# A change to a kernel

A Trainium2 kernel in Tile. Each change is traced through the code before it is run; then its result is given, and at the end why.

## The inputs

From the reference program:

~~~python
kernel_name = 'mk_adaln_d1_jaxref_r8_81eb31'
~~~

The reference program's inputs, by name, type and shape:

~~~text
L0_attn_x: float32 [32, 256, 128]
L0_attn_Wq: float32 [128, 128]
L0_attn_Wk: float32 [128, 128]
L0_attn_Wv: float32 [128, 256]
L0_attn_Wg: float32 [128, 256]
L0_attn_gk_w1: float32 [128, 16]
L0_attn_gk_w2: float32 [16, 128]
L0_attn_gk_b2: float32 [128]
L0_attn_g_norm_w: float32 [64]
L0_attn_Wo: float32 [256, 128]
L0_ffn_norm1_w: float32 [128]
L0_ffn_norm2_w: float32 [128]
L0_ffn_Wq: float32 [128, 128]
L0_ffn_Wdkv: float32 [64, 128]
L0_ffn_Wuk: float32 [128, 64]
L0_ffn_Wuv: float32 [128, 64]
L0_ffn_Wo: float32 [128, 128]
L0_ffn_ln_g: float32 [64]
L0_ffn_ln_b: float32 [64]
L0_ffn_gate_w: float32 [4, 128]
L0_ffn_gate_b: float32 [4]
L0_ffn_W1: float32 [4, 512, 128]
L0_ffn_b1: float32 [4, 512]
L0_ffn_W2: float32 [4, 128, 512]
L0_ffn_b2: float32 [4, 128]
L0_c: float32 [32, 128]
L0_wmod: float32 [128, 768]
~~~

## The kernel

This version passes the check below. Parts that the changes do not touch are left out, as marked.

~~~python
import sys
from contextlib import ExitStack, contextmanager
import concourse.bass as bass
import concourse.tile as tile
from concourse import mybir
from concourse._compat import with_exitstack
F32 = mybir.dt.float32
BF16 = mybir.dt.bfloat16
U32 = mybir.dt.uint32
AF = mybir.ActivationFunctionType
ALU = mybir.AluOpType
AX = mybir.AxisListType
PSUM = bass.MemoryType.PSUM
P = 128
L = 256
GH, GDK, GDV = 4, 32, 64
CH = 64
MID = 64
AH, AD = 16, 8
NE, FF = 4, 512
FC = FF // P
LAT = 64
NEG = -(2.0 ** 120)
T = 2 * L
NT = T // P
GROUPS = (3, 3, 3, 3, 2)
DENSE = 2
GT = max(GROUPS) * NT
NBLK = max(GROUPS) * NT + NE - 1
WROW = FF + FC * P + FC + P
ENGINES = ("PE", "DVE", "ACT", "POOL", "SP")
class Held:
    def __init__(self, kind, name, look, key):
        self.kind, self.name, self.look, self.key = kind, name, look, key
        self.reads, self.writes, self.left, self.real = [], [], 0, None
class View:
    def __init__(self, held, ap, steps=()):
        self.held, self.ap, self.steps = held, ap, steps
    def _then(self, f):
        return View(self.held, f(self.ap), self.steps + (f,))
    def __getitem__(self, k):
        return self._then(lambda a: a[k])
    def rearrange(self, *args, **kw):
        return self._then(lambda a: a.rearrange(*args, **kw))
    def unsqueeze(self, at):
        return self._then(lambda a: a.unsqueeze(at))
    def to_broadcast(self, shape):
        return self._then(lambda a: a.to_broadcast(shape))
    def bitcast(self, dt):
        return self._then(lambda a: a.bitcast(dt))
    @property
    def shape(self):
        return self.ap.shape
    def now(self):
        ap = self.held.real
        for f in self.steps:
            ap = f(ap)
        return ap
    def box(self):
        if self.held.whole:
            return None
        (row, n), *free = self.ap.ap
        size = 2 if self.ap.dtype == BF16 else 4
        p = self.ap.start_partition()
        lo = self.ap.offset - p * row
        return p, p + n, lo * size, (lo + sum(s * (k - 1) for s, k in free) + 1) * size
def meet(a, b):
    return a is None or b is None or (a[0] < b[1] and b[0] < a[1] and a[2] < b[3] and b[2] < a[3])
class Op:
    def __init__(self, key):
        self.key, self.ways, self.deps, self.helds, self.after = key, [], set(), [], []
        self.soon, self.apart, self.behind = False, 0, None
class Hand:
    def __init__(self, plan, engine, real):
        self.plan, self.engine, self.real = plan, engine, real
    def __getattr__(self, name):
        def call(*args, **kw):
            f = sys._getframe(1)
            self.plan.record(self.engine, getattr(self.real, name), name, args, kw, f.f_lineno)
        return call
class Plan:
    def __init__(self, nc, tc, kinds):
        self.nc, self.tc, self.kinds = nc, tc, kinds
        self.ops, self.key, self.step = [], 0.0, 0.0
        self.joined = self.choice = None
        self.soon, self.apart = False, 0
        self.also = [], []
        self.tensor = Hand(self, "PE", nc.tensor)
        self.vector = Hand(self, "DVE", nc.vector)
        self.scalar = Hand(self, "ACT", nc.scalar)
        self.gpsimd = Hand(self, "POOL", nc.gpsimd)
        self.sync = Hand(self, "SP", nc.sync)
    WAIT = {"PE": 300, "DVE": 300, "ACT": 300, "POOL": 0, "SP": 0}
    GAIN = 1.0
    TURN = 400
    def at(self, start, span, ops):
        self.key, self.step = start, span / ops
    def held(self, kind, name, look, whole=False):
        h = Held(kind, name, look, self.key)
        h.whole = whole
        return h
    def fixed(self, ap):
        h = Held(None, None, ap, self.key)
        h.whole, h.real = False, ap
        return View(h, ap)
    def token(self):
        h = Held(None, None, None, self.key)
        h.whole = True
        return View(h, None)
    @contextmanager
    def with_tokens(self, reads=(), writes=()):
        self.also = reads, writes
        yield
        self.also = [], []
    def tile(self, kind, shape, name, dt=F32):
        pool, full, slots, spare, whole, look = self.kinds[kind]
        view = View(self.held(kind, name, look, whole), look)
        if dt != F32:
            view = view.bitcast(dt)
        n = 1
        for k in shape[1:]:
            n *= k
        flat = view[0 : shape[0], 0:n]
        if len(shape) == 2:
            return flat
        names = "abcd"[: len(shape) - 1]
        return flat.rearrange(
            f"p ({' '.join(names)}) -> p {' '.join(names)}",
            **{c: k for c, k in zip(names[1:], shape[2:])},
        )
    def record(self, engine, call, name, args, kw, line, reads=None, writes=None, ns=None, land=0):
# ... lines 132 to 163 left out
    def port(self, engine, name, writes, reads):
        if engine == "POOL":
            return name not in ("memset", "iota", "dma_start")
        if engine != "DVE":
            return False
        def inside(v):
            return v.held.kind not in ("ps", "sc") and v.ap is not None
        tensors = [v for v in reads if inside(v) and v.ap.free_size() > 1]
        fast = name in ("tensor_scalar", "tensor_copy") and all(map(inside, (*writes, *reads)))
        return fast or (len(tensors) > 1 and name not in ("bn_stats", "bn_aggr"))
# ... lines 174 to 186 left out
            return 190 + n * {"affine_select": 0.9, "tensor_scalar": 5.2}.get(name, 2.1), 0
# ... lines 188 to 194 left out
        per = 1.94 if name == "tensor_tensor_scan" else 1.05
        return 150 + n * per + 60 * (pointers + (name == "stream_shuffle")), 0
    def new(self):
        op = Op(self.key)
        op.soon, op.apart = self.soon, self.apart
        self.key += self.step
        self.ops.append(op)
        return op
    @contextmanager
    def together(self, ns=None):
        op = self.joined = self.new()
        op.add = ns is None
        yield
        self.joined = None
        if ns is not None:
            op.ways[0][1] = ns
    @contextmanager
    def either(self):
        self.choice = self.new()
        yield
        self.choice = None
    def run(self, window):
# ... lines 217 to 231 left out
        for op in ops:
            for h in op.helds:
                if h.kind and h not in placed:
                    placed.add(h)
                    h.key, h.taken = op.key, False
                    queue[h.kind].append(h)
        for q in queue.values():
# ... lines 239 to 244 left out
        while len(order) < len(ops):
# ... lines 246 to 249 left out
            for op in ready:
# ... lines 251 to 257 left out
                for kind, hs in need.items():
                    fr = free[kind]
                    spare = self.kinds[kind][3]
                    if len(fr) < len(hs):
                        ok = False
                        break
                    if len(fr) - len(hs) < spare:
# ... lines 265 to 267 left out
                        if max(h.key for h in hs) > q[oldest[kind]].key + 1e-9 and len(hs) == 1:
                            ok = False
                            break
                    slot = max(slot, sorted(fr)[len(hs) - 1] + 60)
# ... lines 272 to 274 left out
                for way in op.ways:
# ... lines 276 to 279 left out
                    if op.apart:
                        t = max(t, last + op.apart)
                    for d in op.deps:
                        alike = d.engine == e and (e == "PE" or not d.land)
# ... lines 284 to 304 left out
            if op.apart:
                last = t
            op.way = way
            order.append(op)
            done.add(op)
            ready.remove(op)
            for h in op.helds:
# ... lines 312 to 325 left out
    def stuck(self, ready, free, queue):
        return "no instruction can go on: " + str([(op.key, op.ways[0][2][0][3]) for op in ready])
    def emit(self):
        def now(x):
            return x.now() if isinstance(x, View) else x
        for op in self.order:
            for call, args, kw, line in op.way[2]:
                for h in op.helds:
                    if h.kind and h.real is None:
                        pool, full, *_ = self.kinds[h.kind]
                        h.real = pool.tile(list(full), F32, tag=h.kind, name=h.name)
                with self.nc.source_location(__file__, line):
                    op.made = call(*(now(x) for x in args), **{k: now(x) for k, x in kw.items()})
            if op.behind is not None and op.behind not in op.deps:
                self.tc.add_manual_dep(
                    op.made.ins, op.behind.made.ins.name,
                    mybir.DependencyInfo(mybir.DependencyClass.Sync, mybir.DependencyReason.SCHED_ONLY),
                )
def bc(ap, at, n):
    out = ap.unsqueeze(at)
    shape = list(out.shape)
    shape[at] = n
    return out.to_broadcast(shape)
@with_exitstack
def adaln_block(ctx: ExitStack, tc: tile.TileContext, d, out):
    nc = tc.nc
    x_d = d["x"]
    B = x_d.shape[0]
    NSTEP = B // 2
    const = ctx.enter_context(tc.tile_pool(name="const", bufs=1))
    dram = ctx.enter_context(tc.tile_pool(name="dram", bufs=1, space=bass.MemoryType.DRAM))
    with tc.tile_pool(name="looks", bufs=1) as looks:
        look = looks.tile([P, 2048], F32, name="look")
    kinds = {}
    for kind, n, slots, spare in (
        ("wide", 2048, 8, 1), ("mid", 512, 34, 4), ("half", 256, 12, 3), ("small", 128, 12, 1),
        ("tiny", 64, 24, 2), ("w", WROW, 3, 0), ("sc", 2048, 1, 0), ("ps", 512, 4, 1),
    ):
        space = {"space": PSUM} if kind in ("sc", "ps") else {}
        pool = ctx.enter_context(tc.tile_pool(name="p_" + kind, bufs=slots, **space))
        kinds[kind] = (pool, [P, n], slots, spare, bool(space), look[:, 0:n])
    R = Plan(nc, tc, kinds)
    nc.scalar.preload_act_table_set("natural_log_exp_and_others")
    def keep(shape, name, dt=F32):
        return R.fixed(const.tile(list(shape), dt, name=name)[:])
    def load(name, shape, eng, key):
        R.at(key, 0.0, 1)
        t = keep(shape, "w_" + name)
        eng.dma_start(t, d[name])
        return t
    state = {}
    wmod = R.tile("wide", [P, 6 * P], "wmod")
    cT = load("cT", [P, B], R.sync, -9.0)
    R.at(-8.9, 0.02, 1)
    R.scalar.dma_start(wmod[:, 0 : 2 * P], d["wmod"][:, 0 : 2 * P])
    cs = keep([P, 1028], "w_consts")
    ident, bd, tri = cs[:, 0:128], cs[:, 128:384], cs[:, 384:512]
    cos, sin, jm = cs[:, 512:768], cs[:, 768:1024], cs[:, 1024:1028]
    for at, end, src, key, eng in (
        (0, 128, 0, -8.8, R.gpsimd), (128, 512, 512, -7.0, R.gpsimd), (512, 1028, 1408, -4.0, R.sync)
    ):
        R.at(key, 0.0, 1)
        eng.dma_start(cs[:, at:end], d["consts"][:, src : src + end - at])
    gk1T = load("gk1T", [16, P], R.sync, -8.0)
    gk2 = load("gk2", [16, P], R.scalar, -8.0)
    a_wkv = load("a_wkv", [P, P + L], R.scalar, -7.9)
    gkc = keep([P, 2], "gkc")
    R.at(-7.8, 0.001, 1)
    R.sync.dma_start(gkc[:, 0:1], d["gkb"].rearrange("o p -> p o"))
    R.vector.tensor_scalar(gkc[:, 1:2], gkc[:, 0:1], -1.0, None, ALU.mult)
    a_wg = load("a_wg", [P, L], R.gpsimd, -7.7)
    a_wq = load("a_wq", [P, P], R.scalar, -7.6)
    cols = load("cols", [P, 21], R.sync, -7.5)
    gnw, n1w, n2w = cols[:, 0:1], cols[:, 1:2], cols[:, 2:3]
    lncol = keep([P, 2], "lncol")
    R.at(-4.6, 0.01, 1)
    for k in range(2):
        R.gpsimd.dma_start(lncol[k * LAT : (k + 1) * LAT, :], d["cols"][0:LAT, 3:5])
    lng, lnb = lncol[:, 0:1], lncol[:, 1:2]
    R.at(-6.0, 0.01, 1)
    R.scalar.dma_start(wmod[:, 2 * P : 6 * P], d["wmod"][:, 2 * P : 6 * P])
    a_wo = load("a_wo", [P, 2, P], R.gpsimd, -5.0)
    f_wd = load("f_wd", [P, LAT], R.gpsimd, -4.5)
    f_wq = keep([P, P], "w_f_wq")
    R.at(-4.4, 0.01, 1)
    R.gpsimd.dma_start(f_wq, d["f_wq"][:, 0, :])
    f_wk, f_wv = keep([P, P], "w_f_wk"), keep([P, P], "w_f_wv")
    R.at(-4.3, 0.01, 1)
    for k in range(2):
        R.gpsimd.dma_start(f_wk[k * LAT : (k + 1) * LAT, :], d["f_wk"][:, k, :])
        R.gpsimd.dma_start(f_wv[k * LAT : (k + 1) * LAT, :], d["f_wv"])
    gw = load("gw", [P, NE], R.gpsimd, -3.0)
    R.at(-3.0, 0.0, 1)
    gbb = keep([P, NE], "gbb")
    R.gpsimd.dma_start(gbb, d["gb"].partition_broadcast(P))
    R.at(-2.5, 0.001, 1)
    f_wo = keep([P, 2, P], "f_wo")
    R.gpsimd.memset(f_wo, 0.0)
    for g in range(4):
        for i in range(2):
            r, hd = 32 * g + (AD + 1) * (1 - i), 4 * g + i
            for h in range(2):
                R.gpsimd.dma_start(
                    f_wo[r : r + AD, h, :], d["f_wo"][(hd + 2 * h) * AD : (hd + 2 * h + 1) * AD, :]
                )
    counted = []
    R.at(-5.0, 0.001, 1)
    for name, n, step, channel in (("blk", NBLK, 1, 0), ("jrow", GT, P, 0), ("pcol", 1, 1, NE)):
        t = keep([P, n], name)
        R.gpsimd.iota(
            t, [[step, n]], base=0, channel_multiplier=channel,
            allow_small_or_imprecise_dtypes=True,
        )
        counted.append(t)
    blk, jrow, pcol = counted
    def filled(shape, name, value, key, dt=F32):
        R.at(key, 0.0, 1)
        t = keep(shape, name, dt)
        R.gpsimd.memset(t, value)
        return t
    eps5 = filled([P, 1], "eps5", 1e-5, -9.0)
    eps6 = filled([P, 1], "eps6", 1e-6, -9.0)
    one = filled([P, 1], "one", 1.0, -9.0)
    cmask = keep([P, P], "cmask")
    R.at(-6.9, 0.001, 1)
    R.vector.tensor_scalar(cmask, tri, 0.0, None, ALU.is_ge)
    R.vector.tensor_sub(cmask, cmask, ident)
    R.vector.tensor_scalar(cmask, cmask, -1.0, 1.0, ALU.mult, ALU.add)
    headsum = keep([P, P], "headsum")
    R.at(-5.5, 0.001, 1)
    R.gpsimd.memset(headsum, 0.0)
    for k in range(2):
        part = slice(k * GDV, (k + 1) * GDV)
        R.gpsimd.memset(headsum[part, part], 1.0)
    pri = keep([P, NE], "pri")
    R.at(-3.0, 0.0, 1)
    for e in range(NE):
        R.gpsimd.memset(pri[:, e : e + 1], float(NE - e))
    before = filled([P, P], "before", 1.0, -3.0, BF16)
    R.gpsimd.affine_select(before, before, [[1, P]], ALU.is_gt, 0.0, base=0, channel_multiplier=-1)
    onesb = filled([P, P], "onesb", 1.0, -3.0, BF16)
    none = filled([P, NE], "none", 0.0, -3.0)
    zrow = filled([P, P], "zrow", 0.0, -2.5)
    R.at(-4.0, 0.001, 1)
    identb = keep([P, P], "identb", BF16)
    R.vector.tensor_copy(identb, ident)
    mask = keep([P, P], "mask", BF16)
    R.vector.tensor_copy(mask, tri)
    R.at(-3.5, 0.001, 1)
    selc = keep([P, 4], "selc")
    R.vector.tensor_reduce(
        selc, ident.rearrange("p (g x j) -> p j g x", g=4, j=4)[:, :, :, 0:2], AX.XY, ALU.add
    )
    sel = keep([P, 4, P], "sel", BF16)
    R.vector.tensor_copy(sel, bc(selc, 2, P))
    nmx = [filled([P, 2, 4, 32], f"nmx{b}", 0.0, -2.9, BF16) for b in range(2)]
    vms = []
    for k in range(2):
        vm = filled([P, NT, AH, 32], f"vm{k}", 0.0, -2.8 + k)
        pairs = vm.rearrange("p n (h i) c -> p (n h) (i c)", i=2)
        R.gpsimd.memset(pairs[:, :, 2 * AD + 1 : 2 * AD + 2], 1.0)
        R.gpsimd.memset(pairs[:, :, 32 + AD : 32 + AD + 1], 1.0)
        places = pairs[:, :, AD + 1 : AD + 47].rearrange("p n (i c) -> p n i c", c=23)
        vms.append((vm, places[:, :, :, 0:AD]))
    def ps(name):
        return R.tile("ps", [P, 512], name)
    def sc(name):
        return R.tile("sc", [P, 4, 512], name)
    def mm(n, cols):
        return n * (2 * max(116, 0.88 * cols) + 8)
    def mm4(n, cols):
        return n * 2 * max(140, 1.04 * cols)
    def mmb(n, cols):
        return n * (22 + 0.43 * cols)
    def rsqrt(v, n, eps, scale, name):
        r = R.tile("tiny", [P, n], name)
        R.scalar.activation(r, v, AF.Ln, bias=eps, scale=scale)
        R.scalar.activation(r, r, AF.Exp, scale=-0.5)
        return r
    def normalise(dst, src, name, times=1):
        s6 = R.tile("tiny", [P, NT, 6], f"s6{name}")
        mv = R.tile("tiny", [P, NT, 2], f"mv{name}")
# ... lines 508 to 512 left out
        nb = R.tile("tiny", [P, NT], f"nb{name}")
        R.vector.scalar_tensor_tensor(nb, mv[:, :, 0], -1.0, r, ALU.mult, ALU.mult)
        for i in range(NT):
            to, of = dst[:, i, :], src[:, i, :]
            if times > 1:
                to, of = to.rearrange("p (k f) -> p k f", k=times), bc(of, 1, times)
            mean, rs = mv[:, i, 0:1], r[:, i : i + 1]
            with R.either():
                R.vector.tensor_scalar(to, of, mean, rs, ALU.subtract, ALU.mult)
                R.scalar.activation(to, of, AF.Identity, bias=nb[:, i : i + 1], scale=rs)
    def rms_normalise(dst, src, name):
        sq = R.tile("small", [P, P], f"sq{name}")
        ss = R.tile("tiny", [P, NT], f"ss{name}")
        for i in range(NT):
            R.scalar.activation(sq, src[:, i, :], AF.Square, accum_out=ss[:, i : i + 1])
        r = rsqrt(ss, NT, eps6, 1.0 / P, f"rr{name}")
        for i in range(NT):
            with R.either():
                R.vector.tensor_scalar(dst[:, i, :], src[:, i, :], r[:, i : i + 1], None, ALU.mult)
                R.scalar.activation(dst[:, i, :], src[:, i, :], AF.Copy, scale=r[:, i : i + 1])
    def transposed(src, name, width=P):
        pt = ps(f"tp{name}")
        with R.together(20 + NT * 115):
            for i in range(NT):
                R.tensor.transpose(pt[0:width, i * P : (i + 1) * P], src[:, i, :], ident)
        return pt
    def add(out, a, b):
        with R.either():
            R.gpsimd.tensor_add(out, a, b)
            R.vector.tensor_add(out, a, b)
    def mul(out, a, b):
        with R.either():
            R.gpsimd.tensor_mul(out, a, b)
            R.vector.tensor_mul(out, a, b)
    def log_sigmoid(ls, z):
        R.scalar.activation(ls, z, AF.Abs)
        R.scalar.activation(ls, ls, AF.Exp, scale=-1.0)
        R.scalar.activation(ls, ls, AF.Ln, bias=one)
        R.vector.scalar_tensor_tensor(ls, z, 0.0, ls, ALU.min, ALU.subtract)
    saT, caT, w12 = keep([P, B], "saT"), keep([P, B], "caT"), keep([P, P], "w12")
    mod_d = dram.tile([B, 4 * P], F32, name="mod_d")
    R.at(-8.5, 0.001, 1)
    csl, scT = keep([P, B], "csl"), keep([P, B], "scT")
    log_sigmoid(csl, cT)
    R.scalar.activation(csl, csl, AF.Exp)
# ... lines 558 to 565 left out
    R.vector.tensor_copy(saT, modT_ps[:, 0:B])
    R.vector.tensor_scalar(caT, modT_ps[:, B : 2 * B], 1.0, None, ALU.add)
    R.at(-7.5, 0.001, 1)
    w12_ps = ps("w12")[:, 0:P]
    with R.together(mm(1, P)):
        R.tensor.matmul(w12_ps, lhsT=gk1T, rhs=gk2, start=True, stop=True)
    R.vector.tensor_copy(w12, w12_ps)
    R.at(-5.0, 0.001, 1)
    mod_ps = ps("mod")[0:B]
    with R.together(mm(1, 512)):
        R.tensor.matmul(mod_ps, lhsT=scT, rhs=wmod[:, 2 * P : 6 * P], start=True, stop=True)
    mrow = R.tile("mid", [B, 4, P], "mrow")
    for j in (0, 3):
        m = mod_ps[:, j * P : (j + 1) * P]
        mag = R.tile("small", [B, P], f"mag{j}")
        R.scalar.activation(mag, m, AF.Abs)
        sg = R.tile("small", [B, P], f"sg{j}")
        R.vector.tensor_scalar(sg, m, 0.0, 2.0, ALU.is_ge, ALU.mult)
        R.vector.tensor_scalar(sg, sg, -1.0, None, ALU.add)
        R.vector.scalar_tensor_tensor(mrow[:, j, :], mag, 0.25, sg, ALU.max, ALU.mult)
    R.vector.tensor_copy(mrow[:, 1, :], mod_ps[:, P : 2 * P])
    R.vector.tensor_scalar(mrow[:, 2, :], mod_ps[:, 2 * P : 3 * P], 1.0, None, ALU.add)
    mod_rows = R.token()
    with R.with_tokens(writes=(mod_rows,)):
        R.sync.dma_start(mod_d, mrow.rearrange("b k f -> b (k f)"))
    wtab = dram.tile([P * NE, WROW], F32, name="wtab")
    wrows = wtab.rearrange("(p e) f -> p e f", e=NE)
    table = [R.token() for _ in range(4)]
    for key, t, eng, to, src in (
        (0.5, table[0], R.sync, wrows[:, :, 0:FF], d["w1"]),
        (0.8, table[1], R.sync, wrows[:, :, FF : 2 * FF], d["w2"].rearrange("p e c f -> p e (c f)")),
        (0.2, table[2], R.gpsimd, wrows[:, :, 2 * FF : 2 * FF + FC],
         cols[:, 5:21].rearrange("p (e c) -> p e c", e=NE)),
# ... lines 599 to 601 left out
        with R.with_tokens(writes=(t,)):
            eng.dma_start(to, src)
    def fetch(s):
        xt = R.tile("mid", [P, NT, P], f"x{s}")
        R.sync.dma_start(
            xt.rearrange("p (b i) f -> p b i f", b=2),
            x_d[2 * s : 2 * s + 2].rearrange("b (i p) f -> p b i f", p=P),
        )
        state[s] = {"x": xt}
    def fetch_mod(s, name, k, n):
        mod = R.tile("half" if n == 1 else "mid", [P, 2, n, P], f"mod_{name}{s}")
        with R.with_tokens(reads=(mod_rows,)):
            R.sync.dma_start(
                mod.rearrange("p b k f -> p b (k f)"),
                mod_d[2 * s : 2 * s + 2, k * P : (k + n) * P].partition_broadcast(P),
            )
        return mod
    def gla(s):
        xt = state[s]["x"]
        ga = fetch_mod(s, "a", 0, 1)
        xh = R.tile("mid", [P, NT, P], f"xh{s}")
        normalise(xh, xt, f"a{s}")
        pt = transposed(xh, f"a{s}")
        hT = R.tile("mid", [P, T], f"hT{s}")
        for b in range(2):
            g = 2 * s + b
            with R.either():
                R.vector.tensor_scalar(
                    hT[:, b * L : (b + 1) * L], pt[:, b * L : (b + 1) * L],
                    caT[:, g : g + 1], saT[:, g : g + 1], ALU.mult, ALU.add,
                )
                R.scalar.activation(
# ... lines 634 to 639 left out
        ls = R.tile("mid", [P, T], f"ls{s}")
        R.scalar.activation(ls, z, AF.Abs, bias=gkc[:, 0:1])
        R.scalar.activation(ls, ls, AF.Exp, scale=-1.0)
        R.scalar.activation(ls, ls, AF.Ln, bias=one)
        low = R.tile("mid", [P, T], f"low{s}")
        R.scalar.activation(low, z, AF.Relu, bias=gkc[:, 1:2], scale=-1.0)
        upto = R.tile("mid", [P, NT, P], f"upto{s}")
# ... lines 647 to 651 left out
        dist = R.tile("mid", [P, NT, P], f"dist{s}")
# ... lines 653 to 656 left out
        eb = R.tile("mid", [P, T], f"eb{s}")
        R.scalar.activation(eb, flat, AF.Exp, scale=-1.0 / 16.0)
        kg = R.tile("mid", [P, T], f"kg{s}")
        R.scalar.activation(kg, flat, AF.Exp, scale=1.0 / 16.0)
        ed = R.tile("tiny", [P, 2], f"ed{s}")
# ... lines 662 to 665 left out
        val = [R.tile("mid", [P, 2, L], f"val{s}_{b}") for b in range(2)]
# ... lines 667 to 685 left out
        qg = R.tile("mid", [P, T], f"qg{s}")
        R.vector.scalar_tensor_tensor(qg, qT, GDK ** -0.5, eb, ALU.mult, ALU.mult)
        khT = R.tile("half", [P, 2, P], f"khT{s}")
# ... lines 689 to 698 left out
        kh = R.tile("half", [P, 2, P], f"kh{s}")
# ... lines 700 to 711 left out
        hst = R.tile("small", [P, 2, GDV], f"hst{s}")
        R.vector.tensor_mul(hst, u, bc(ed, 2, GDV))
        sig = [R.tile("mid", [P, T], f"sig{s}_{c}") for c in range(2)]
        for c in range(2):
            g_ps = ps(f"g{s}_{c}")
            with R.together(mm(1, 512)):
                R.tensor.matmul(
                    g_ps, lhsT=a_wg[:, c * P : (c + 1) * P], rhs=hT, start=True, stop=True
                )
            low = R.tile("mid", [P, T], f"glow{s}_{c}")
            R.scalar.activation(sig[c], g_ps, AF.Abs)
            R.scalar.activation(sig[c], sig[c], AF.Exp, scale=-1.0)
            R.scalar.activation(low, g_ps, AF.Relu, scale=-1.0)
            R.scalar.activation(sig[c], sig[c], AF.Ln, bias=one)
            add(sig[c], sig[c], low)
            R.scalar.activation(sig[c], sig[c], AF.Exp, scale=-1.0)
            R.vector.tensor_mul(sig[c], g_ps, sig[c])
        am = R.tile("wide", [P, GH, NT, P], f"am{s}")
        a_ps = sc(f"a{s}")
        with R.together(mm4(4, P)):
            for i in range(NT):
                for h in range(GH):
# ... lines 734 to 739 left out
        flat = am.rearrange("p h i t -> p (h i) t")
        R.scalar.copy(flat, a_ps.rearrange("p h (i t) -> p (h i) t", i=NT))
        R.gpsimd.affine_select(
            flat, flat, [[0, GH * NT], [1, P]], ALU.is_ge, 0.0, base=0, channel_multiplier=-1
        )
        oT = [R.tile("mid", [P, T], f"oT{s}_{c}") for c in range(2)]
        for c in range(2):
            o = ps(f"o{s}_{c}")
            with R.together(1.15 * mm(6, P)):
                for n in range(NT):
                    b, i = n // 2, n % 2
                    for k in range(2):
                        h = 2 * c + k
                        R.tensor.matmul(
                            o[k * GDV : (k + 1) * GDV, n * P : (n + 1) * P],
                            lhsT=val[b][:, i, h * GDV : (h + 1) * GDV], rhs=am[:, h, n, :],
                            start=(n == 0), stop=False, skip_group_check=True,
                        )
                for b in range(2):
                    n = 2 * b + 1
                    for k in range(2):
                        r = slice((2 * c + k) * GDK, (2 * c + k + 1) * GDK)
                        R.tensor.matmul(
                            o[k * GDV : (k + 1) * GDV, n * P : (n + 1) * P],
                            lhsT=hst[r, b, :], rhs=qg[r, n * P : (n + 1) * P],
                            start=False, stop=(b == 1), skip_group_check=True,
                        )
            osq = R.tile("mid", [P, T], f"osq{s}_{c}")
            R.scalar.activation(osq, o, AF.Square)
            ss = ps(f"oss{s}_{c}")
            with R.together(mm(1, 512)):
                R.tensor.matmul(ss, lhsT=headsum, rhs=osq, start=True, stop=True)
            r = R.tile("mid", [P, T], f"ro{s}_{c}")
            R.scalar.activation(r, ss, AF.Ln, bias=eps5, scale=1.0 / GDV)
            R.scalar.activation(r, r, AF.Exp, scale=-0.5)
            R.vector.scalar_tensor_tensor(oT[c], o, gnw, r, ALU.mult, ALU.mult)
            mul(oT[c], oT[c], sig[c])
        w_ps = ps(f"wo{s}")
        with R.together(mm(8, P)):
            for n in range(NT):
                for c in range(2):
# ... lines 781 to 784 left out
        x1 = R.tile("mid", [P, NT, P], f"x1{s}")
        for b in range(2):
            R.vector.tensor_mul(
                x1[:, 2 * b : 2 * b + 2, :],
                w_ps[:, b * L : (b + 1) * L].rearrange("p (i f) -> p i f", i=2),
                bc(ga[:, b, 0, :], 1, 2),
            )
        add(x1, x1, xt)
        state[s]["x1"] = x1
    def front(s):
        x1 = state[s]["x1"]
        mod = fetch_mod(s, "b", 1, 2)
        h2 = R.tile("mid", [P, NT, P], f"h2{s}")
        normalise(h2, x1, f"b{s}")
        h2v = h2.rearrange("p (b i) f -> p b i f", b=2)
        mul(h2v, h2v, bc(mod[:, :, 1, :], 2, 2))
        add(h2v, h2v, bc(mod[:, :, 0, :], 2, 2))
        xn = R.tile("mid", [P, NT, P], f"xn{s}")
        rms_normalise(xn, h2, f"b{s}")
        pt = transposed(xn, f"b{s}")
        xnT = R.tile("mid", [P, T], f"xnT{s}")
        with R.either():
            R.scalar.activation(xnT, pt, AF.Copy, scale=n1w)
            R.vector.tensor_scalar(xnT, pt, n1w, None, ALU.mult)
        def table(tab):
            return bc(tab, 1, 2)
        def halves(ap):
            return ap.rearrange("p (b t) -> p b t", b=2)
        l_ps = ps(f"lat{s}")
        with R.together(mm(4, LAT)):
            for i in range(NT):
                R.tensor.matmul(
# ... lines 817 to 819 left out
        lat = R.tile("mid", [P, NT, P], f"latn{s}")
        normalise(lat, l_ps[:, 0 : NT * LAT].rearrange("p (i f) -> p i f", i=NT), f"l{s}", 2)
        qm = R.tile("wide", [P, 4, T], f"qm{s}")
        q_ps = ps(f"q{s}")
        with R.together(mm(1, 512)):
            R.tensor.matmul(q_ps, lhsT=f_wq, rhs=xnT, start=True, stop=True)
        turned = R.tile("mid", [P, T], f"turn{s}")
        R.vector.stream_shuffle(turned, q_ps, [i ^ (AD // 2) for i in range(32)])
        part = R.tile("mid", [P, T], f"rotq{s}")
        R.vector.tensor_mul(halves(part), halves(q_ps), table(cos))
        mul(halves(turned), halves(turned), table(sin))
        add(qm[:, 3, :], part, turned)
        for j in range(4):
            with R.either():
                R.vector.tensor_scalar(qm[:, j, :], qm[:, 3, :], jm[:, j : j + 1], None, ALU.mult)
                R.scalar.activation(qm[:, j, :], qm[:, 3, :], AF.Copy, scale=jm[:, j : j + 1])
        pt = transposed(lat, f"l{s}")
        latT = R.tile("mid", [P, T], f"latT{s}")
        with R.either():
            R.vector.tensor_scalar(latT, pt, lng, lnb, ALU.mult, ALU.add)
            R.scalar.activation(latT, pt, AF.Identity, bias=lnb, scale=lng)
        kT = R.tile("mid", [P, T], f"akT{s}")
        k_ps = [ps(f"k{s}_{j}") for j in range(2)]
        rows = [slice(k * LAT, (k + 1) * LAT) for k in range(2)]
        with R.together(1.2 * mm(1, 512)):
            for j in range(2):
                R.tensor.matmul(
                    k_ps[j], lhsT=f_wk[rows[j], :], rhs=latT[rows[j], :], start=True, stop=True
                )
        part = R.tile("mid", [P, T], f"rotk{s}")
        R.vector.tensor_mul(halves(kT), halves(k_ps[0]), table(cos))
        R.vector.tensor_mul(halves(part), halves(k_ps[1]), table(sin))
        add(kT, kT, part)
        v_ps = [ps(f"v{s}_{j}") for j in range(2)]
        with R.together(1.4 * mm(2, P)):
            for i in range(2):
                for j in range(2):
                    n = 2 * j + i
                    R.tensor.matmul(
                        v_ps[j][:, i * P : (i + 1) * P],
                        lhsT=latT[rows[j], n * P : (n + 1) * P], rhs=f_wv[rows[j], :],
                        start=True, stop=True,
                    )
        vals = R.token()
        with R.with_tokens(reads=state.get(s - 2, {}).get("read", ()), writes=(vals,)):
            for j in range(2):
                v4 = v_ps[j][:, 0:L].rearrange("p (n i e) -> p n i e", i=2, e=AD)
                to = vms[s % 2][1][:, j * L // 16 : (j + 1) * L // 16]
                with R.either():
                    R.scalar.copy(to, v4)
                    R.vector.tensor_copy(to, v4)
        state[s].update(h2=h2, qm=qm, kT=kT, vals=vals)
    def core(s):
        h2, qm, kT, vals = (state[s][k] for k in ("h2", "qm", "kT", "vals"))
        vm = vms[s % 2][0]
        attT = [R.tile("mid", [P, 2, L], f"attT{s}_{b}") for b in range(2)]
        nm = [R.tile("tiny", [P, 2, 4, 4], f"nm{s}_{b}") for b in range(2)]
        read = []
        def masked_scores(b, qb, j0, per):
            n_k, t0 = qb + 1, b * L
            banks = sc(f"s{s}_{b}{qb}{j0}")
            with R.together(mm4(per, n_k * P) + mmb(4, per * P)):
                for g in range(4):
                    last = banks[:, g].rearrange("p (a c k) -> p a c k", a=per, c=n_k)[:, :, qb, :]
                    R.tensor.matmul(
                        last, lhsT=identb, rhs=bc(mask, 1, per), start=True, stop=False,
                        skip_group_check=True,
                    )
                for j in range(per):
                    for g in range(4):
                        r = slice(g * 32, g * 32 + 32)
                        R.tensor.matmul(
                            banks[:, g, j * n_k * P : (j + 1) * n_k * P],
                            lhsT=qm[r, j0 + j, t0 + qb * P : t0 + (qb + 1) * P],
                            rhs=kT[r, t0 : t0 + n_k * P],
                            start=False, stop=(j == per - 1), skip_group_check=True,
                        )
            R.vector.tensor_reduce(
                nm[b][:, qb, :, j0 : j0 + per], banks.rearrange("p g (a k) -> p g a k", a=per),
                AX.X, ALU.max, negate=True,
            )
        def turned_maxima(b):
            R.soon = True
            nx = nmx[b]
            was, now = state.get("nmx" + str(b), ()), R.token()
            with R.with_tokens(reads=was, writes=(now,)):
                R.vector.tensor_copy(nx[:, :, :, 0:4], nm[b])
                R.vector.tensor_tensor(nx[:, :, :, 4:8], nm[b], nx[:, :, :, 0:4], ALU.subtract)
            t_ps = R.tile("ps", [P, 1024], f"nt{s}_{b}", BF16)
            turned = R.token()
            with R.with_tokens(reads=(now,), writes=(turned,)), R.together(140):
                for qb in range(2):
                    R.tensor.transpose(
                        t_ps[:, qb * P : (qb + 1) * P], nx[:, qb].rearrange("p g r -> p (g r)"),
                        identb,
                    )
            state["nmx" + str(b)] = (turned,)
            nmT = R.tile("small", [P, L], f"nmT{s}_{b}", BF16)
            R.vector.tensor_copy(nmT, t_ps[:, 0:L])
            R.soon = False
            return nmT
        def probabilities(b, nmT, kb, j0):
            per, q0 = (2, 0) if kb == 0 else (4, P)
            t0, nq = b * L, L - q0
            banks = sc(f"t{s}_{b}{kb}{j0}")
            with R.together(mmb(per, nq // 2) + mm4(1, 500)):
                for j in range(per):
                    for g in range(4):
                        r = slice(g * 32, g * 32 + 8)
                        R.tensor.matmul(
                            banks[:, g, j * nq : (j + 1) * nq], lhsT=sel[r, j0 + j, :],
                            rhs=nmT[r, q0:L], start=(j == 0), stop=False, skip_group_check=True,
                        )
                for g in range(4):
                    r = slice(g * 32, g * 32 + 32)
                    R.tensor.matmul(
                        banks[:, g], lhsT=kT[r, t0 + kb * P : t0 + (kb + 1) * P],
                        rhs=qm[r, j0 : j0 + per, t0 + q0 : t0 + L],
                        start=False, stop=True, skip_group_check=True,
                    )
            pT = R.tile("wide", [P, 4, 512], f"pT{s}_{b}{kb}{j0}")
            R.scalar.activation(pT, banks, AF.Exp, scale=AD ** -0.5)
            part = pT.rearrange("p g (a q) -> p (g a) q", a=per)[:, :, 0:P]
            R.gpsimd.affine_select(
                part, part, [[0, 4 * per], [1, P]], ALU.is_ge, 0.0, base=0, channel_multiplier=-1
            )
            return pT
        def values(b, h, o, pair, later):
            done = R.token()
            with R.with_tokens(reads=(vals,), writes=(done,)), R.together(1.08 * (mm(2, L) + mm(2, P))):
                for kb in range(2):
                    for i in range(2):
                        for g in range(4):
# ... lines 953 to 957 left out
                            R.tensor.matmul(
                                o[32 * g : 32 * g + 32, h * L + q0 : (h + 1) * L],
                                lhsT=vm[:, 2 * b + kb, hd, :], rhs=rhs,
                                start=(h == 0 and kb == 0 and i == 0),
                                stop=(h == 1 and kb == 1 and i == 1), skip_group_check=True,
                            )
            read.append(done)
        def divided(b, o):
            sums = R.tile("mid", [P, 512], f"sums{s}_{b}")
            R.vector.stream_shuffle(sums, o, [8] * 9 + [17] * 9 + [8] * 14)
            R.scalar.activation(sums, sums, AF.Ln)
            R.scalar.activation(sums, sums, AF.Exp, scale=-1.0)
            R.vector.tensor_mul(
                attT[b], o.rearrange("p (h q) -> p h q", h=2),
                sums.rearrange("p (h q) -> p h q", h=2),
            )
        def attend(b, nmT):
            later = probabilities(b, nmT, 1, 0)
            pair = probabilities(b, nmT, 0, 0)
            o = ps(f"ao{s}_{b}")
            values(b, 0, o, pair, later)
            pair = probabilities(b, nmT, 0, 2)
            values(b, 1, o, pair, later)
            divided(b, o)
# ... lines 982 to 989 left out
        w_ps = ps(f"fo{s}")
        with R.together(mm(8, P)):
            for i in range(NT):
                for h in range(2):
# ... lines 994 to 998 left out
        x3 = R.tile("mid", [P, NT, P], f"x3{s}")
        R.vector.tensor_add(x3, w_ps.rearrange("p (i f) -> p i f", i=NT), h2)
        state[s].update(x3=x3, read=read)
    groups, sorted_rows = [], []
    for k in range(2):
        xs = dram.tile([NBLK * P, P], F32, name=f"xs{k}")
        zero = R.token()
        R.at(1.0 + 2 * k, 0.0, 1)
        with R.with_tokens(writes=(zero,)):
            R.gpsimd.dma_start(xs.rearrange("(b p) f -> p b f", p=P), bc(zrow, 1, NBLK))
        sorted_rows.append({"xs": xs, "was": [zero]})
    for g, n in enumerate(GROUPS):
        nb = n * NT + NE - 1
        groups.append({
            "first": sum(GROUPS[:g]), "n": n, "nb": nb, "rows": sorted_rows[g % 2], "x": [],
            "ys": dram.tile([nb * P, P], F32, name=f"ys{g}"),
        })
    assert sum(GROUPS) + DENSE == NSTEP
    def group_of(s):
        return next(g for g in groups if g["first"] <= s < g["first"] + g["n"])
    def gate(s):
        return fetch_mod(s, "g", 3, 1)[:, :, 0, :]
    def gated(s):
        x1, x3 = state[s]["x1"], state[s]["x3"]
        xn = R.tile("mid", [P, NT, P], f"xm{s}")
        rms_normalise(xn, x3, f"d{s}")
        pt = transposed(xn, f"d{s}")
        xT = R.tile("mid", [P, T], f"xmT{s}")
        with R.either():
            R.scalar.activation(xT, pt, AF.Copy, scale=n2w)
            R.vector.tensor_scalar(xT, pt, n2w, None, ALU.mult)
        g_ps = ps(f"gate{s}")
        with R.together(mm(4, NE)):
            for i in range(NT):
                R.tensor.matmul(
                    g_ps[:, i * NE : (i + 1) * NE], lhsT=xT[:, i * P : (i + 1) * P], rhs=gw,
                    start=True, stop=True,
                )
        lg = R.tile("tiny", [P, NT, NE], f"lg{s}")
        R.vector.tensor_add(
            lg, g_ps[:, 0 : NT * NE].rearrange("p (i e) -> p i e", i=NT), bc(gbb, 1, NT)
        )
        mx = R.tile("tiny", [P, NT], f"mx{s}")
        R.vector.tensor_reduce(mx, lg, AX.X, ALU.max)
        R.vector.tensor_tensor(lg, lg, bc(mx, 2, NE), ALU.is_equal)
        R.vector.tensor_mul(lg, lg, bc(pri, 1, NT))
        R.vector.tensor_reduce(mx, lg, AX.X, ALU.max)
        oh = R.tile("tiny", [P, NT, NE], f"oh{s}", BF16)
        R.vector.tensor_tensor(oh, lg, bc(mx, 2, NE), ALU.is_equal)
        base = R.tile("mid", [P, NT, P], f"base{s}")
        gb = gate(s)
        mul(
            base.rearrange("p (b i) f -> p b i f", b=2),
            x3.rearrange("p (b i) f -> p b i f", b=2), bc(gb, 2, 2),
        )
        add(base, base, x1)
        return xn, xT, oh, base, gb
    def route(s):
        g = group_of(s)
        k, n = s - g["first"], g["n"]
        if k == 0:
            g["oh"], g["slot"], g["count"] = [], [], none
        xn, _, oh, base, _ = gated(s)
        g["x"].append(xn)
        g["oh"].append(oh)
        r_ps = ps(f"rank{s}")[:, 0 : (NT + 1) * NE]
        with R.together(150):
            R.tensor.matmul(
                r_ps[:, 0 : NT * NE], lhsT=before, rhs=oh.rearrange("p i e -> p (i e)"),
                start=True, stop=False, skip_group_check=True,
            )
            for i in range(NT):
                R.tensor.matmul(
                    r_ps[:, (i + 1) * NE :], lhsT=onesb, rhs=bc(oh[:, i], 1, NT - i),
                    start=False, stop=(i == NT - 1), skip_group_check=True,
                )
        rank = R.tile("tiny", [P, NT + 1, NE], f"rank{s}")
        R.vector.tensor_add(
            rank, r_ps.rearrange("p (i e) -> p i e", e=NE), bc(g["count"], 1, NT + 1)
        )
        g["count"] = rank[:, NT]
        mine = R.tile("tiny", [P, NT, NE], f"mine{s}")
        R.vector.tensor_mul(mine, rank[:, 0:NT], oh)
        slot = R.tile("tiny", [P, NT], f"slot{s}")
        R.vector.tensor_reduce(slot, mine, AX.X, ALU.add)
        g["slot"].append(slot)
        kept = dram.tile([P, NT * P], F32, name=f"kept{s}")
        state[s].update(kept=kept, keeps=R.token())
        with R.with_tokens(writes=(state[s]["keeps"],)):
            R.sync.dma_start(kept, base.rearrange("p i f -> p (i f)"))
    def all_weights():
        w1 = R.tile("wide", [P, NE, FF], "w1")
        R.sync.dma_start(w1, d["w1"])
        w2 = R.tile("wide", [P, NE, FC, P], "w2")
        R.sync.dma_start(w2, d["w2"])
        b2 = R.tile("mid", [P, NE, P], "b2")
        R.sync.dma_start(
            b2.rearrange("p e f -> p (e f)"),
            d["b2"].rearrange("e f -> (e f)").partition_broadcast(P),
        )
        return w1, w2, b2
    def dense(s, w1, w2, b2):
        _, xT, oh, base, gb = gated(s)
        acc = R.tile("mid", [P, NT, P], f"acc{s}")
        for e in range(NE):
            ht = R.tile("wide", [P, FC, T], f"ht{s}_{e}")
            for c in range(FC):
                h_ps = ps(f"h{s}_{e}{c}")
                with R.together(mm(1, T)):
                    R.tensor.matmul(
                        h_ps, lhsT=w1[:, e, c * P : (c + 1) * P], rhs=xT, start=True, stop=True
                    )
                bias = cols[:, 5 + e * FC + c : 6 + e * FC + c]
                with R.either():
                    R.scalar.activation(ht[:, c], h_ps, AF.Relu, bias=bias)
                    R.vector.tensor_scalar(ht[:, c], h_ps, bias, 0.0, ALU.add, ALU.max)
            y_ps = ps(f"y{s}_{e}").rearrange("p (i f) -> p i f", i=NT)
            with R.together(mm(16, P)):
                for i in range(NT):
                    for c in range(FC):
# ... lines 1119 to 1122 left out
            y = acc if e == 0 else R.tile("mid", [P, NT, P], f"ye{s}_{e}")
            R.vector.tensor_add(y, y_ps, bc(b2[:, e, :], 1, NT))
            mul(y, y, bc(oh[:, :, e], 2, P))
            if e:
                add(acc, acc, y)
        for b in range(2):
            half = acc[:, 2 * b : 2 * b + 2, :]
            mul(half, half, bc(gb[:, b, :], 1, 2))
            add(half, half, base[:, 2 * b : 2 * b + 2, :])
            R.sync.dma_start(out[2 * s + b].rearrange("(i p) f -> p i f", p=P), half)
    def scatter(table, idx, src, pause, puts):
        nc.gpsimd.memset(pause, 0.0)
        now = nc.gpsimd.indirect_dma_start(
            out=table[:], out_offset=bass.IndirectOffsetOnAxis(ap=idx, axis=0),
            in_=src, in_offset=None,
        )
        for was in puts:
            tc.declare_no_dep(now.ins, was.ins, reason="places differ")
        puts.append(now)
        return now
    def take(out, table, idx):
        return nc.gpsimd.indirect_dma_start(
            out=out, out_offset=None, in_=table[:],
            in_offset=bass.IndirectOffsetOnAxis(ap=idx, axis=0),
        )
    def indirect(call, args, reads, writes, land):
        R.record(
            "POOL", call, "indirect", args, {}, sys._getframe(1).f_lineno, reads, writes, 960, land
        )
    def tables(g):
        n, nb = g["n"], g["nb"]
        s, nj = g["first"], g["n"] * NT
        def temp(name, shape, dt=F32):
            return R.tile("tiny", list(shape), f"{name}{s}", dt)
        over = temp("over", [P, NE, nj])
        R.vector.tensor_tensor(over, bc(g["count"], 2, nj), bc(jrow[:, 0:nj], 1, NE), ALU.is_gt)
        blocks = temp("blocks", [P, NE])
        R.vector.tensor_reduce(blocks, over, AX.X, ALU.add)
        end = temp("end", [P, NE])
        R.gpsimd.memset(end[:, 0:1], 0.0)
        for e in range(NE - 1):
            R.vector.tensor_add(end[:, e + 1 : e + 2], end[:, e : e + 1], blocks[:, e : e + 1])
        shift = temp("shift", [P, NE])
        R.vector.tensor_scalar(shift, end, float(P), None, ALU.mult)
        moved = temp("moved", [P, n, NT, NE])
        place = temp("place", [P, n, NT])
        yidx = temp("yidx", [P, n, NT], U32)
        filled = []
        puts = []
        for k in range(n):
            R.vector.tensor_mul(moved[:, k], g["oh"][k], bc(shift, 1, NT))
        R.vector.tensor_reduce(place, moved, AX.X, ALU.add)
        for k in range(n):
            R.vector.tensor_add(yidx[:, k], place[:, k], g["slot"][k])
        ge = temp("ge", [P, NE - 1, nb])
        R.vector.tensor_tensor(ge, bc(blk[:, 0:nb], 1, NE - 1), bc(end[:, 1:NE], 2, nb), ALU.is_ge)
        expert = temp("expert", [P, nb])
        R.vector.tensor_reduce(expert, ge.rearrange("p e b -> p b e"), AX.X, ALU.add)
        widx = temp("widx", [P, nb], U32)
        R.vector.tensor_scalar(widx, expert, 1.0, pcol, ALU.mult, ALU.add)
        pause = temp("pause", [P, 1])
        xs, was = g["rows"]["xs"], g["rows"]["was"]
        g["rows"]["was"] = []
        for k in range(n):
            for i in range(NT):
# ... lines 1188 to 1192 left out
                )
                filled.append(t)
        g.update(widx=widx, yidx=yidx, filled=filled, stored=[])
    def experts(g, start, span):
        s, nb = g["first"], g["nb"]
        R.at(start - 0.2, 0.1, 60)
        tables(g)
        for b in range(nb):
            R.at(start + span * b / nb, 0.1, 20)
            w = R.tile("w", [P, WROW], f"w{s}_{b}")
            idx = g["widx"][:, b : b + 1]
            indirect(lambda w, idx: take(w, wtab, idx), (w, idx), (idx, *table), (w,), 4500)
            x = R.tile("small", [P, P], f"xb{s}_{b}")
# ... lines 1206 to 1212 left out
            xT = R.tile("small", [P, P], f"xT{s}_{b}")
# ... lines 1214 to 1223 left out
            ht = R.tile("mid", [P, FC, P], f"ht{s}_{b}")
# ... lines 1225 to 1237 left out
            y = R.tile("small", [P, P], f"y{s}_{b}")
# ... lines 1239 to 1243 left out
    def finish(s):
        g = group_of(s)
        gb = gate(s)
        base = R.tile("mid", [P, NT, P], f"back{s}")
        with R.with_tokens(reads=(state[s]["keeps"],)):
            R.sync.dma_start(base.rearrange("p i f -> p (i f)"), state[s]["kept"])
        res = R.tile("mid", [P, NT, P], f"res{s}")
        R.apart = 4000
# ... lines 1252 to 1256 left out
        R.apart = 0
# ... lines 1258 to 1266 left out
        for part, start, span, n in (
            (gla, s - 2.3, 1.0, 100), (front, s - 1.15, 1.0, 65), (core, float(s), 1.0, 55),
        ):
# ... lines 1270 to 1293 left out
    same = (a[:, None] // CH) == (a[None, :] // CH)
    upto = same & (a[:, None] <= a[None, :])
    after = same & (a[:, None] > a[None, :])
    bd = (a[:, None] // GDK) == (np.arange(L)[None, :] // GDV)
    tri = np.where(a[None, :] <= a[:, None], 0.0, NEG)
# ... lines 1299 to 1301 left out
    cos, sin = np.cos(ang.astype(np.float64)), np.sin(ang.astype(np.float64))
    sin = np.where((a % AD < half)[:, None], -sin, sin)
    sc = AD ** -0.5
    jm = (a[:, None] // AD) % 4 == np.arange(4)[None, :]
    parts = [np.eye(P), upto / 16.0, after / 16.0, upto, bd, tri, cos * sc, sin * sc, cos, sin, jm]
    return np.ascontiguousarray(np.concatenate(parts, axis=1).astype(np.float32))
def kernel(**inputs):
# ... lines 1309 to 1313 left out
    def col(v):
        c = np.zeros((P, 1), v.dtype)
        c[: v.size, 0] = v
        return c
# ... lines 1318 to 1351 left out
    aps = {
        k[3:]: nc.dram_tensor(k, v.shape, mybir.dt.from_np(v.dtype), kind="ExternalInput").ap()
# ... lines 1354 to 1356 left out
    out = nc.dram_tensor("out_0", shape, F32, kind="ExternalOutput").ap()
# ... lines 1358 to 1362 left out
~~~

## The check

Each version is built for the chip and then run in the instruction-level simulator with its race detector on. The run must end, and the outputs must be finite and agree with the reference within bounds. A version can fail by a data race, a semaphore race, a deadlock, NaN or inf, wrong values, a read of memory that it has not written, or a refusal by the build. The simulator fills memory that was never written with NaN and refuses most reads of bytes that still belong to an earlier tile. Tile gives a tile its slot at its first write; tiles of one tag take their slots in the order in which the code first writes them, while other ready work may be reordered; a deadlock over slots is found when the kernel is built.

## Change 1, to the kernel above

~~~diff
--- before.py
+++ after.py
@@ -378,11 +378,11 @@
     cT = load("cT", [P, B], R.sync, -9.0)
     R.at(-8.9, 0.02, 1)
     R.scalar.dma_start(wmod[:, 0 : 2 * P], d["wmod"][:, 0 : 2 * P])
-    cs = keep([P, 1028], "w_consts")
-    ident, bd, tri = cs[:, 0:128], cs[:, 128:384], cs[:, 384:512]
-    cos, sin, jm = cs[:, 512:768], cs[:, 768:1024], cs[:, 1024:1028]
+    cs = keep([P, 644], "w_consts")
+    ident = cs[:, 0:128]
+    cos, sin, jm = cs[:, 128:384], cs[:, 384:640], cs[:, 640:644]
     for at, end, src, key, eng in (
-        (0, 128, 0, -8.8, R.gpsimd), (128, 512, 512, -7.0, R.gpsimd), (512, 1028, 1408, -4.0, R.sync)
+        (0, 128, 0, -8.8, R.gpsimd), (128, 644, 1408, -4.0, R.sync)
     ):
         R.at(key, 0.0, 1)
         eng.dma_start(cs[:, at:end], d["consts"][:, src : src + end - at])
@@ -414,7 +414,10 @@
     for k in range(2):
         R.gpsimd.dma_start(f_wk[k * LAT : (k + 1) * LAT, :], d["f_wk"][:, k, :])
         R.gpsimd.dma_start(f_wv[k * LAT : (k + 1) * LAT, :], d["f_wv"])
-    gw = load("gw", [P, NE], R.gpsimd, -3.0)
+    R.at(-3.0, 0.001, 1)
+    gw = keep([P, 32], "w_gw")
+    R.gpsimd.memset(gw, 0.0)
+    R.gpsimd.dma_start(gw[:, 0:NE], d["gw"])
     R.at(-3.0, 0.0, 1)
     gbb = keep([P, NE], "gbb")
     R.gpsimd.dma_start(gbb, d["gb"].partition_broadcast(P))
@@ -446,11 +449,6 @@
     eps5 = filled([P, 1], "eps5", 1e-5, -9.0)
     eps6 = filled([P, 1], "eps6", 1e-6, -9.0)
     one = filled([P, 1], "one", 1.0, -9.0)
-    cmask = keep([P, P], "cmask")
-    R.at(-6.9, 0.001, 1)
-    R.vector.tensor_scalar(cmask, tri, 0.0, None, ALU.is_ge)
-    R.vector.tensor_sub(cmask, cmask, ident)
-    R.vector.tensor_scalar(cmask, cmask, -1.0, 1.0, ALU.mult, ALU.add)
     headsum = keep([P, P], "headsum")
     R.at(-5.5, 0.001, 1)
     R.gpsimd.memset(headsum, 0.0)
@@ -469,8 +467,8 @@
     R.at(-4.0, 0.001, 1)
     identb = keep([P, P], "identb", BF16)
     R.vector.tensor_copy(identb, ident)
-    mask = keep([P, P], "mask", BF16)
-    R.vector.tensor_copy(mask, tri)
+    mask = filled([P, P], "mask", 0.0, -3.5, BF16)
+    R.gpsimd.affine_select(mask, mask, [[1, P]], ALU.is_ge, NEG, base=0, channel_multiplier=-1)
     R.at(-3.5, 0.001, 1)
     selc = keep([P, 4], "selc")
     R.vector.tensor_reduce(
@@ -878,13 +876,16 @@
         def masked_scores(b, qb, j0, per):
             n_k, t0 = qb + 1, b * L
             banks = sc(f"s{s}_{b}{qb}{j0}")
-            with R.together(mm4(per, n_k * P) + mmb(4, per * P)):
-                for g in range(4):
-                    last = banks[:, g].rearrange("p (a c k) -> p a c k", a=per, c=n_k)[:, :, qb, :]
-                    R.tensor.matmul(
-                        last, lhsT=identb, rhs=bc(mask, 1, per), start=True, stop=False,
-                        skip_group_check=True,
-                    )
+            with R.together(mm4(per, n_k * P) + 16 * (3 + 4 * per)):
+                for i in range(4):
+                    for k in range(4):
+                        c = (i + k) % 4
+                        r = slice(c * 32, c * 32 + 32)
+                        last = banks[:, (c - i) % 4].rearrange("p (a c k) -> p a c k", a=per, c=n_k)
+                        R.tensor.matmul(
+                            last[:, :, qb, r], lhsT=mask[r, :], rhs=bc(identb[r, r], 1, per),
+                            start=(i == 0), stop=False, skip_group_check=True,
+                        )
                 for j in range(per):
                     for g in range(4):
                         r = slice(g * 32, g * 32 + 32)
@@ -1027,16 +1028,23 @@
         with R.either():
             R.scalar.activation(xT, pt, AF.Copy, scale=n2w)
             R.vector.tensor_scalar(xT, pt, n2w, None, ALU.mult)
-        g_ps = ps(f"gate{s}")
-        with R.together(mm(4, NE)):
+        t_ps = ps(f"gt{s}")[:, 0:P]
+        with R.together(280):
             for i in range(NT):
                 R.tensor.matmul(
-                    g_ps[:, i * NE : (i + 1) * NE], lhsT=xT[:, i * P : (i + 1) * P], rhs=gw,
+                    t_ps[32 * i : 32 * i + 32, :], lhsT=gw, rhs=xT[:, i * P : (i + 1) * P],
                     start=True, stop=True,
                 )
+        gt = R.tile("small", [P, P], f"gt{s}")
+        with R.either():
+            R.scalar.copy(gt, t_ps)
+            R.vector.tensor_copy(gt, t_ps)
+        g_ps = ps(f"gate{s}")[:, 0:P]
+        with R.together(130):
+            R.tensor.transpose(g_ps, gt, ident)
         lg = R.tile("tiny", [P, NT, NE], f"lg{s}")
         R.vector.tensor_add(
-            lg, g_ps[:, 0 : NT * NE].rearrange("p (i e) -> p i e", i=NT), bc(gbb, 1, NT)
+            lg, g_ps.rearrange("p (i e) -> p i e", i=NT)[:, :, 0:NE], bc(gbb, 1, NT)
         )
         mx = R.tile("tiny", [P, NT], f"mx{s}")
         R.vector.tensor_reduce(mx, lg, AX.X, ALU.max)
~~~

### Trace

1. Hunks in order.
- H1: `cs` shrinks from 1028 to 644 columns; the names `bd` and `tri` go; `cos, sin, jm` move to 128:384, 384:640, 640:644; the GpSimd DMA of source 512:896 goes.
- H2: `gw` becomes `[P, 32]`, memset to 0, then a DMA into columns 0:4.
- H3: `cmask` and its three vector instructions go.
- H4: `mask` (bf16) is built by memset 0 and `affine_select` instead of copied from `tri`.
- H5: `masked_scores` seeds the four banks of `sc` with 16 matmuls of K=32 instead of 4 of K=128.
- H6: the gate logits are computed transposed into `t_ps` (tag `ps`), copied to `gt` (tag `small`), transposed into `g_ps` (tag `ps`).

2. H1, offsets. The second DMA is `cs[:, 128:644]` from `src : src + end - at` = 1408:1924. In `parts` the widths are 128, 128, 128, 128, 256, 128, then 256 each for `cos * sc`, `sin * sc`, `cos`, `sin`, then 4. `cos` starts at 512+256+128+512 = 1408, `sin` at 1664, `jm` at 1920, end 1924. These land at 128, 384, 640, matching the new slices.

3. H1 and H3, removed names. Is `bd`, `tri` or `cmask` still read? Printed readers of `tri` were the `cmask` line and `tensor_copy(mask, tri)`, both removed. `bd` and `cmask` have no printed reader; `gla` has left-out lines around `upto` (647 to 651) and `hst` (700 to 711), so this is not decided by printed lines. `cmask` evaluates to 1 − (strict lower triangle), a candidate scan operand for `upto`. The diff touches nothing in `gla`, so a reader there would stop the build at trace time. This stays open as a possibility. The removed DMA and vector work ordered nothing printed besides `cmask` and `mask`.

4. H2. The memset writes `gw[:, 0:32]`, the DMA overwrites columns 0:4, both on POOL. The Trainium skill, "DMA: Bandwidth & Descriptors", states that waits happen on the issuing sequencer, so queue order alone is not the guard; Tile tracks write-after-write on the `w_gw` tile. `Plan` keeps the order through overlapping `box()` ranges (bytes 0..128 and 0..16), with `record` partly left out. `f_wo` relies on the same overlap test. All 32 columns are written before the matmul reads them. GpSimd memset on SBUF is legal.

5. H4, values. Existing use: `before` with `[[1, P]]`, `channel_multiplier=-1`, `is_gt` keeps the input where column − partition > 0. So `mask[p, f]` = 0 where f ≥ p, `NEG` otherwise. `NEG` = −2^120 is exact in bf16. This is the transpose of `tri`.

6. H5, arithmetic. `out = lhsT.T @ rhs` with `lhsT=mask[r, :]` (32×128) and `rhs` = `identb[r, r]` repeated `per` times gives `out[q, a, k'] = mask[32c+k', q]`, which is 0 where q ≥ key 32c+k', else `NEG`. That equals `tri[q, key]`. Each sum has one `NEG` and 31 zeros, finite. Both operands are bf16 and start at partition 32c.

7. H5, loop by hand. The bank is `(c - i) % 4` with c = (i+k) % 4, which equals k.
- i=0: (bank 0, c 0), (1, 1), (2, 2), (3, 3), all `start=True`.
- i=1: (0, 1), (1, 2), (2, 3), (3, 0).
- i=2: (0, 2), (1, 3), (2, 0), (3, 1).
- i=3: (0, 3), (1, 0), (2, 1), (3, 2).
Every bank receives all four column strips of block `qb`. The rearrange needs per·n_k·128 = 512: per=4 for qb=0, per=2 for qb=1, unchanged.

8. H5, written-bits. One `start=True` per bank, the first write there, with M=128, so all four quadrants clear. Strips at i=1..3 address other columns, find bits clear and overwrite. Score matmuls then add on block `qb` and overwrite block 0 when qb=1. The values are right if the writes are ordered.

9. H5, row tiles against banks. The row tile of each matmul is c, from the start partition 32c. The Trainium skill, "PSUM — Partial Sum Buffer", states that different row tiles may not access one bank at the same time, that software must synchronise them, and that such writes raise a collision or give silently wrong sums. In the old code the seed was a full K=128 matmul, and the score matmuls used row tile g for bank g only. Now bank 0 is written by row tile 0 (matmul 1), tile 1 (matmul 5), tile 2 (matmul 9), tile 3 (matmul 13), then tile 0 again by the first score matmul (number 17). All write partitions 0..127, so they share bank × quadrant; disjoint columns do not help.

10. Does anything separate matmul 1 from matmul 5? The rotation keeps adjacent matmuls on different banks. Matmul 5 (row tile 1, bank 0) follows matmul 2 on its own row tile, and matmul 2 overlaps matmul 1. The Trainium skill, "TensorE: Matmul & The Clock Gate", states that matmuls start and end in program order while those on different row groups run concurrently; that does not put the end of matmul 1 before the start of matmul 5. A timing argument suggests matmul 5 begins after matmul 2 streams out, but that is not a semaphore. Tile gives two TensorE instructions queue order only, which is insufficient across row tiles of one tiling mode writing one bank × quadrant; all four banks are one tile `sc`. The matmuls sit in one `R.together`, which `emit` issues back to back with no manual dependency inside. The unchanged code avoids this pattern: `k_ps` and `v_ps` take one PSUM tile per row half. One printed counter-case: in `gla`, `o` takes `hst[r, b, :]` from row tiles 2c and 2c+1, but into partitions 0:64 and 64:128, different quadrants. It does not cover this case. No printed line orders matmul 1 before matmul 5 by completion: a bank conflict in the first `masked_scores` call, on every schedule.

11. H6, layout. `lhsT=gw` is K=128, M=32; the output is `t_ps[32i : 32i+32, 0:128]`, column tiles at 0, 32, 64, 96. Each `start=True` clears its own quadrant only. `t_ps[32i+e, t]` is the logit of token t of tile i. All 128 partitions are written, rows e ≥ 4 with zeros, so the copy into `gt` reads no unwritten bytes. The fp32 transpose gives `g_ps[t, 32i+e]`; the rearrange with `i=NT` gives e=32, and `[:, :, 0:NE]` matches `lg` `[P, 4, 4]`. One PSUM input to the vector add, which is legal.

12. H6, slots. `t_ps` frees after the copy, `gt` after the transpose, `g_ps` after the add. `pt` is free once `xT` is written. At most two `ps` slots of 4 are involved, and one `small` slot of 12; no cycle shows. PSUM banks stay 4 + 4, and SBUF use shrinks.

13. Weighing. Offsets, mask values, written-bits and the gate path close. The removed names stay open only in unprinted lines. The printed fault is step 10: four row tiles write each `sc` bank with queue order alone. A build-time refusal of that pattern is possible but not shown. The forecast is a PSUM bank conflict reported as a data race in `masked_scores`; a pass would need queue order plus the four-instruction spacing to count as ordering.

Verdict before the run: it fails with a data race (chance of passing: 36 in 100).

### Result

The version failed with a data race.

~~~text
PsumBankConflict: PSUM bank conflict (core 0): PE WRITE(s0_000_925) and the earlier PE WRITE(s0_000_925) both use PSUM bank 0, partitions 0-31, and nothing orders them: the earlier instruction is PE instruction #202 and engine PE is only synchronized with PE instructions through #196. PSUM collision: two Tensor Engine matmuls from different row tiles (stationary operands at SBUF partitions 0 and 32, tiling mode 32x128) write the same PSUM bank quadrant (partitions 0-127 and 0-127) without ordering. The PE array runs different row tiles of one tiling mode concurrently; on trn2 this is NRT error 1004 (PSUM_COLLISION) at 4 or more fp32 columns per matmul and silently wrong sums at 1-2 columns.
Prior Instruction I-926 :  PE Matmult out=[dt.float32@s0_000_925_set:[[2048, 128], [128, 4], [1, 32]]] in=[dt.bfloat16@identb_120_set:[[128, 32], [0, 4], [1, 32]], dt.bfloat16@mask_121_set:[[128, 32], [1, 128]]] start_tensor_calc=True stop_tensor_calc=False tile_size=(32, 128) tile_position=(0, 0) ldweights=False 
Current Instruction I-930 :  PE Matmult out=[dt.float32@s0_000_925_set+32:[[2048, 128], [128, 4], [1, 32]]] in=[dt.bfloat16@identb_120_set+4128:[[128, 32], [0, 4], [1, 32]], dt.bfloat16@mask_121_set+4096:[[128, 32], [1, 128]]] start_tensor_calc=False stop_tensor_calc=False tile_size=(32, 128) tile_position=(32, 0) ldweights=False 
None
None
~~~

## Trying a fix

Step 9 of the trace found this, and step 10 the missing order: `I-926` and `I-930` are matmuls 1 and 5, both on PSUM bank 0 of `s0_000_925`, with stationary operands at partitions 0 and 32. A repair must give each bank one row tile, g, with the four key strips supplied there.

~~~diff
--- before.py
+++ after.py
@@ -569,4 +569,15 @@
         R.tensor.matmul(w12_ps, lhsT=gk1T, rhs=gk2, start=True, stop=True)
     R.vector.tensor_copy(w12, w12_ps)
+    R.at(-3.4, 0.001, 1)
+    maskq = keep([P, 4, P], "maskq", BF16)
+    mq_ps = ps("mq")
+    with R.together(mmb(16, P)):
+        for g in range(4):
+            for c in range(4):
+                R.tensor.matmul(
+                    mq_ps[32 * g : 32 * g + 32, c * P : (c + 1) * P],
+                    lhsT=identb[:, 32 * c : 32 * c + 32], rhs=mask, start=True, stop=True,
+                )
+    R.vector.tensor_copy(maskq, mq_ps.rearrange("p (c q) -> p c q", c=4))
     R.at(-5.0, 0.001, 1)
     mod_ps = ps("mod")[0:B]
@@ -879,10 +890,10 @@
             with R.together(mm4(per, n_k * P) + 16 * (3 + 4 * per)):
                 for i in range(4):
-                    for k in range(4):
-                        c = (i + k) % 4
-                        r = slice(c * 32, c * 32 + 32)
-                        last = banks[:, (c - i) % 4].rearrange("p (a c k) -> p a c k", a=per, c=n_k)
+                    for g in range(4):
+                        r = slice(g * 32, g * 32 + 32)
+                        last = banks[:, g].rearrange("p (a c k) -> p a c k", a=per, c=n_k)
                         R.tensor.matmul(
-                            last[:, :, qb, r], lhsT=mask[r, :], rhs=bc(identb[r, r], 1, per),
+                            last[:, :, qb, i * 32 : i * 32 + 32], lhsT=maskq[r, i, :],
+                            rhs=bc(identb[r, r], 1, per),
                             start=(i == 0), stop=False, skip_group_check=True,
                         )
~~~

Seeds and scores of bank g now all come from row tile g, so queue order suffices; the seeds keep K=32. `maskq[32g+k, i, q]` equals `mask[32i+k, q]`, exact in bf16. It costs 1024 bytes per partition, less than the removed 2048, and one short-lived `ps` slot. Its 16 setup matmuls use all rows and separate column tiles, as `values` does. The gate path or an altered plan could still hide a fault, but passing is more likely. Chance of passing: 84 in 100.

The patched version passed the check.

The run shows the race gone and the check found no second fault; the patched version was not run on a chip. The patch cures the fault and keeps the K=32 seeds, at the price of `maskq` and 16 setup matmuls. "A repair must give each bank one row tile" is too strong: a K=128 seed, or ordering by completion, would serve too. The gate hunk was not tested alone.

## Why change 1 failed

The PSUM page cited in step 9 decides it: different row tiles may not access one bank at the same time, and software must order them. Before the change, one K=128 matmul seeded each bank, and score matmuls from row tile g wrote bank g only.

By that page, overlapping writes raise error 1004 on trn2 at four or more columns, and the two reported write 128 each; whether they overlap on a chip was not tried.

The trace in hindsight. The forecast was right, and steps 9 and 10 decided it. One sentence of step 6 is false as written: a sum holds at most one `NEG`, and none where the key is not masked; this did not bear on the result. Step 3 rested on left-out lines of `gla` for readers of `bd` and `cmask`; the version was built and reached the simulator, so no such reader remains. Step 4 rested on the left-out part of `record`, and step 10 on it for what `R.together` collects. The result also settles step 13's doubt: the simulator, not the build, objected. The trace named no second fault, and the run of the patched version showed none.

To carry over. When matmuls use only part of the rows, as after a split of K=128 into K=32 pieces, list for each PSUM bank the start partitions of the SBUF operands of the matmuls that write it. Writes to one bank quadrant from different row tiles of one tiling mode need real ordering; rotating the banks so that the writes are a few instructions apart gives none.
